# A change to a kernel

A Trainium2 kernel in raw Bass. Each change is traced through the code before it is run; then its result is given, and at the end why.

## The inputs

The reference program's inputs, by name, type and shape:

~~~text
L0_attn_x: float32 [1, 1024, 256]
L0_attn_w_qkv: float32 [256, 768]
L0_attn_w_out: float32 [256, 256]
L0_attn_decay_param: float32 [16]
L0_ffn_router_w: float32 [8, 256]
L0_ffn_w_gate_up: float32 [8, 256, 1024]
L0_ffn_w_down: float32 [8, 512, 256]
L0_ffn_shared_gate_up: float32 [256, 1024]
L0_ffn_shared_down: float32 [512, 256]
~~~

## The kernel

This version passes the check below.

~~~python
from contextlib import ExitStack
import concourse.bass as bass
from concourse import mybir
ALU = mybir.AluOpType
ACT = mybir.ActivationFunctionType
AX = mybir.AxisListType
F32 = mybir.dt.float32
F32R = mybir.dt.float32r
BF16 = mybir.dt.bfloat16
I32 = mybir.dt.int32
P = 128
HEADS = 16
EPS_LN = 1e-5
EPS_DEN = 1e-6
SLOTS = 144
HS = SLOTS // 2
WARM = 14
def build(nc, x, w_qkv, w_out, decay_param, router_w, w_gate_up, w_down, shared_gate_up, shared_down, out):
    _, T, D = x.shape
    E, _, F2 = w_gate_up.shape
    F = F2 // 2
    NT = T // P
    KC = D // P
    FC = F // P
    NH = T // 512
    TH = NT // NH
    HC = HEADS // KC
    HD = D // HEADS
    TILES = (T + E * (SLOTS - 1)) // SLOTS
    STEPS = (T - 1) // SLOTS
    ROWS = (TILES + 3) * SLOTS
    x_rows = x.rearrange("a (i p) d -> p (a i) d", p=P)
    out_rows = out.rearrange("a (i p) d -> p (a i) d", p=P)
    sorted_rows = nc.dram_tensor("sorted_rows", (ROWS, D), F32, kind="Internal").ap()
    rden_rows = nc.dram_tensor("rden_rows", (NT * D, P), F32, kind="Internal").ap()
    den_rows = nc.dram_tensor("den_rows", (NT * HEADS, P), F32, kind="Internal").ap()
    with ExitStack() as ctx:
        def sb(name, shape, dt):
            return ctx.enter_context(nc.sbuf_tensor(name, shape, dt))
        def sem(name):
            return ctx.enter_context(nc.semaphore(name))
        ident = sb("ident", [P, P], F32)
        before = sb("before", [P, P], BF16)
        ones = sb("ones", [P, P], BF16)
        nothing = sb("nothing", [P, P], BF16)
        eps = sb("eps", [P, 1], F32)
        root_eps = sb("root_eps", [P, 1], F32)
        head_of = sb("head_of", [P, KC, HEADS], F32)
        head_r = sb("head_r", [P, KC, HEADS], F32R)
        spread = sb("spread", [HEADS, KC, P], F32)
        em = sb("em", [P, E], F32)
        em_int = sb("em_int", [P, E], I32)
        steps_int = sb("steps_int", [P, E, STEPS + 1], I32)
        steps = sb("steps", [P, E, STEPS + 1], F32)
        restart = sb("restart", [P, E, NT], F32)
        ones8 = sb("ones8", [P, E], F32)
        ZK = 16
        ZW = ROWS * D // P // ZK
        zeros = sb("zeros", [P, ZW], F32)
        x_sb = sb("x_sb", [P, NT, D], F32)
        xn = sb("xn", [P, NT, D], F32)
        bn = sb("bn", [P, NT, 6], F32)
        mv = sb("mv", [P, NT, 2], F32)
        ve = sb("ve", [P, NT], F32)
        sd = sb("sd", [P, NT], F32)
        rs = sb("rs", [P, NT], F32)
        rt = sb("rt", [P, NT], F32)
        rstd = sb("rstd", [P, NT], F32)
        shift = sb("shift", [P, NT], F32)
        xT_hi = sb("xT_hi", [P, KC, T], F32R)
        xT_lo = sb("xT_lo", [P, KC, T], F32R)
        router = sb("router", [E, D], F32)
        rT = sb("rT", [P, KC, 2, E], F32R)
        logits = sb("logits", [P, E, NT], F32)
        top = sb("top", [P, NT], F32)
        is_top = sb("is_top", [P, E, NT], F32)
        cand = sb("cand", [P, E, NT], F32)
        first = sb("first", [P, NT], F32)
        chosen = sb("chosen", [P, E, NT], BF16)
        upto = sb("upto", [P, E, NT], F32)
        pos = sb("pos", [P, E, NT], F32)
        over = sb("over", [P, E, STEPS + 1], F32)
        tiles_of = sb("tiles_of", [P, E], F32)
        tiles_upto = sb("tiles_upto", [P, E], F32)
        base = sb("base", [P, E], F32)
        slot = sb("slot", [P, NT], F32)
        slot_row = sb("slot_row", [P, NT], I32)
        plan = sb("plan", [1, E], I32)
        gexp = sb("gexp", [P, NT], F32)
        gone = sb("gone", [P, NT], F32)
        gate = sb("gate", [P, NT], F32)
        wqkv = sb("wqkv", [P, KC, 3 * D], F32)
        wqkv_hi = sb("wqkv_hi", [P, KC, 3 * D], F32R)
        wqkv_lo = sb("wqkv_lo", [P, KC, 3 * D], F32R)
        wout = sb("wout", [P, KC, D], F32)
        dec_h = sb("dec_h", [HEADS, 1], F32)
        dec_in = sb("dec_in", [HEADS, 1], F32)
        dec_e = sb("dec_e", [HEADS, 1], F32)
        dec_1 = sb("dec_1", [HEADS, 1], F32)
        decay = sb("decay", [P, KC], F32)
        ez = sb("ez", [P, 2, 512], F32)
        rz = sb("rz", [P, 2, 512], F32)
        q_sb = sb("q_sb", [P, KC, T], F32)
        ksum = sb("ksum", [P, KC, T], F32)
        kvsum = sb("kvsum", [P, KC, T], F32)
        den = sb("den", [NT * HEADS, P], F32)
        rden = sb("rden", [NT * HEADS, P], F32)
        att_hi = sb("att_hi", [P, KC, T], F32R)
        att_lo = sb("att_lo", [P, KC, T], F32R)
        sgu = sb("sgu", [P, KC, F2], F32)
        sgu_hi = sb("sgu_hi", [P, KC, F2], F32R)
        sgu_lo = sb("sgu_lo", [P, KC, F2], F32R)
        sdn = sb("sdn", [P, FC, D], F32)
        hT_hi = [sb(f"hT_hi{n}", [P, FC, 512], F32R) for n in range(NH)]
        hT_lo = [sb(f"hT_lo{n}", [P, FC, 512], F32R) for n in range(NH)]
        gu = [sb(f"gu{p}", [P, KC, F2], F32) for p in range(2)]
        dn = [sb(f"dn{p}", [P, FC, D], F32) for p in range(2)]
        xgT = sb("xgT", [P, KC, SLOTS], F32)
        yT = sb("yT", [P, KC, SLOTS], F32)
        yrow = sb("yrow", [HS, 2, D], F32)
        early = wqkv[:, :, :].rearrange("p c n -> p (c n)")
        xg = early[0:HS, 0:2 * D].rearrange("p (j d) -> p j d", j=2)
        hr = early[:, 2 * D:2 * D + FC * SLOTS].rearrange("p (f s) -> p f s", f=FC)
        lrow = early[0:2 * E, 0:T].rearrange("p (n t) -> p n t", n=NH)
        second_hi = wqkv_hi[:, :, :].rearrange("p c n -> p (c n)")
        second_lo = wqkv_lo[:, :, :].rearrange("p c n -> p (c n)")
        sdn_hi = second_hi[:, 0:FC * D].rearrange("p (f d) -> p f d", f=FC)
        sdn_lo = second_lo[:, 0:FC * D].rearrange("p (f d) -> p f d", f=FC)
        wout_hi = second_hi[:, FC * D:(FC + KC) * D].rearrange("p (c d) -> p c d", c=KC)
        wout_lo = second_lo[:, FC * D:(FC + KC) * D].rearrange("p (c d) -> p c d", c=KC)
        h_sb = sgu[:, 0, :].rearrange("p (b t) -> p b t", b=2)
        den_h = sgu[0:HEADS, 1, :]
        qk_hi, qk_lo = att_hi, att_lo
        act_sb = rz
        silu_early = early[:, 2 * D:].rearrange("p (b t) -> p b t", b=2)
        def silu_of(k):
            return (act_sb if k == LAST else silu_early)[:, k % 2, :]
        rspread = ksum
        y_tok = q_sb[:, :, :].rearrange("p c (j d) -> p (c j) d", d=D)
        ps = ctx.enter_context(nc.psum_tensor("ps", [P, 8, 512], F32))
        ROUTE = 6
        logit_ps = ps[:, 7, 0:NT * 2 * E].rearrange("p (i h e) -> p e i h", h=2, e=E)
        rank_ps = ps[:, ROUTE, 128:128 + NT * E]
        count_ps = ps[:, ROUTE, 192:192 + NT * E]
        s_x = [sem(f"s_x{n}") for n in range(2 * NH)]
        s_router = sem("s_router")
        s_dec = sem("s_dec")
        s_decp = sem("s_decp")
        s_wk = sem("s_wk")
        s_wv = sem("s_wv")
        s_wq = sem("s_wq")
        s_wout = sem("s_wout")
        s_sgu = sem("s_sgu")
        s_sdn = sem("s_sdn")
        s_gu = [sem(f"s_gu{p}") for p in range(2)]
        s_dn = [sem(f"s_dn{p}") for p in range(2)]
        s_zero = sem("s_zero")
        s_const = sem("s_const")
        s_var = sem("s_var")
        s_sd = sem("s_sd")
        s_rstd = sem("s_rstd")
        s_xn = sem("s_xn")
        s_xna = sem("s_xna")
        s_xT = sem("s_xT")
        s_rT = sem("s_rT")
        s_rhi = sem("s_rhi")
        s_rlo = sem("s_rlo")
        s_xhi = sem("s_xhi")
        s_xlo = sem("s_xlo")
        s_lrow = sem("s_lrow")
        s_lcopy = sem("s_lcopy")
        s_logit = sem("s_logit")
        s_top = sem("s_top")
        s_gexp = sem("s_gexp")
        s_chosen = sem("s_chosen")
        s_rank = sem("s_rank")
        s_slot = sem("s_slot")
        s_plan = sem("s_plan")
        s_xs = sem("s_xs")
        s_scatter = sem("s_scatter")
        s_whk = sem("s_whk")
        s_whq = sem("s_whq")
        s_whv = sem("s_whv")
        s_wlk = sem("s_wlk")
        s_wlv = sem("s_wlv")
        s_wlq = sem("s_wlq")
        s_dece = sem("s_dece")
        s_dech = sem("s_dech")
        s_decay = sem("s_decay")
        s_relu = sem("s_relu")
        s_qkv = sem("s_qkv")
        s_er = sem("s_er")
        s_k = sem("s_k")
        s_kv = sem("s_kv")
        s_ks = sem("s_ks")
        s_kvs = sem("s_kvs")
        s_q = sem("s_q")
        s_qkv_sum = sem("s_qkv_sum")
        s_qk = sem("s_qk")
        s_qkh = sem("s_qkh")
        s_qkl = sem("s_qkl")
        s_den = sem("s_den")
        s_rden = sem("s_rden")
        s_denc = sem("s_denc")
        s_denst = sem("s_denst")
        s_denld = sem("s_denld")
        s_rdram = sem("s_rdram")
        s_spread = sem("s_spread")
        s_att = sem("s_att")
        s_atth = sem("s_atth")
        s_attl = sem("s_attl")
        s_shi = sem("s_shi")
        s_slo = sem("s_slo")
        s_phi = sem("s_phi")
        s_plo = sem("s_plo")
        s_sg = sem("s_sg")
        s_ss = sem("s_ss")
        s_sh = sem("s_sh")
        s_shh = sem("s_shh")
        s_shl = sem("s_shl")
        s_xg0 = sem("s_xg0")
        s_xg = sem("s_xg")
        s_xgT = sem("s_xgT")
        s_xgc = sem("s_xgc")
        s_gup = sem("s_gup")
        s_silu = sem("s_silu")
        s_hr = sem("s_hr")
        s_down = sem("s_down")
        s_yT = sem("s_yT")
        s_yback = sem("s_yback")
        s_yrow = sem("s_yrow")
        s_ystore = sem("s_ystore")
        s_stored = sem("s_stored")
        s_gather = [sem(f"s_gather{i}") for i in range(NT)]
        s_acc = sem("s_acc")
        s_sum = sem("s_sum")
        s_fin = sem("s_fin")
        s_out = sem("s_out")
        s_dve = sem("s_dve")
        block = ctx.enter_context(nc.Block())
        gu_dram = w_gate_up.rearrange("e (c p) n -> e p c n", p=P)
        dn_dram = w_down.rearrange("e (c p) n -> e p c n", p=P)
        LAST = NH * FC - 1
        gate_bank = [4, 0, 2, 4, 0, 2, 4, 2]
        den_bank = [7, 4]
        bank_user = {3: 0, 4: 1, 5: 2, 6: 3}
        def three(o, w_hi, w_lo, m_hi, m_lo, start, stop):
            nc.tensor.matmul(o, w_hi, m_hi, start=start, stop=False)
            nc.tensor.matmul(o, w_hi, m_lo, start=False, stop=False)
            return nc.tensor.matmul(o, w_lo, m_hi, start=False, stop=stop)
        @block.sync
        def _(sp):
            def x_load(n):
                two = slice(2 * n, 2 * n + 2)
                sp.dma_start(x_sb[:, two, :], x_rows[:, two, :]).then_inc(s_x[n], 16)
            def w_load(j, s_w):
                cols = slice(j * D, (j + 1) * D)
                sp.dma_start(wqkv[:, :, cols], w_qkv.rearrange("(c p) n -> p c n", p=P)[:, :, cols]).then_inc(s_w, 16)
            x_load(0)
            x_load(1)
            w_load(1, s_wk)
            sp.wait_ge(s_x[1], 16)
            w_load(2, s_wv)
            x_load(2)
            x_load(3)
            w_load(0, s_wq)
            sp.wait_ge(s_wq, 16)
            sp.dma_start(sgu[:, :, :], shared_gate_up.rearrange("(c p) n -> p c n", p=P)).then_inc(s_sgu, 16)
            sp.wait_ge(s_const, 1)
            sp.dma_start(sorted_rows.rearrange("r d -> (r d)").rearrange("(p k w) -> p k w", p=P, k=ZK),
                         zeros[:, :].unsqueeze(1).broadcast_to([P, ZK, ZW])).then_inc(s_zero, 16)
            sp.dma_start(sdn[:, :, :], shared_down.rearrange("(c p) n -> p c n", p=P)).then_inc(s_sdn, 16)
            sp.dma_start(wout[:, :, :], w_out.rearrange("(c p) n -> p c n", p=P)).then_inc(s_wout, 16)
            for e in range(2):
                sp.dma_start(gu[e][:, :, :], gu_dram[e]).then_inc(s_gu[e], 16)
                sp.dma_start(dn[e][:, :, :], dn_dram[e]).then_inc(s_dn[e], 16)
            ends = []
            def sorted_load(t):
                sp.dma_start(xg, sorted_rows[bass.ds(t * SLOTS + SLOTS, SLOTS), :].rearrange("(j p) d -> p j d", p=HS)).then_inc(s_xg, 16)
            def rows_of(e):
                ends.append(sp.value_load(plan[0:1, e:e + 1], min_val=e + 1, max_val=TILES))
                with sp.Fori(ends[e - 1] if e else 0, ends[e]) as t:
                    sp.wait_ge(s_xgT, t + 2)
                    sorted_load(t + 2)
            def refill(e):
                p = e % 2
                rows_of(e)
                done = ends[e]
                sp.wait_ge(s_gup, 2 * done)
                sp.dma_start(gu[p][:, :, :], gu_dram[e + 2]).then_inc(s_gu[p], 16)
                sp.wait_ge(s_down, done)
                sp.dma_start(dn[p][:, :, :], dn_dram[e + 2]).then_inc(s_dn[p], 16)
            sp.wait_ge(s_scatter, 16 * NT)
            sp.wait_ge(s_wlk, 1)
            sp.wait_ge(s_wlv, 1)
            sp.wait_ge(s_wlq, 1)
            sp.dma_start(xg, sorted_rows[SLOTS:2 * SLOTS, :].rearrange("(j p) d -> p j d", p=HS)).then_inc(s_xg0, 16)
            sp.wait_ge(s_plan, 1)
            sp.wait_ge(s_xgT, 1)
            sp.dma_start(xg, sorted_rows[2 * SLOTS:3 * SLOTS, :].rearrange("(j p) d -> p j d", p=HS)).then_inc(s_xg, 16)
            for e in range(4):
                refill(e)
            sp.wait_ge(s_rdram, 16)
            for c in range(KC):
                sp.dma_start(rspread[:, c, :].rearrange("p (i t) -> p i t", i=NT),
                             rden_rows.rearrange("(i c p) t -> c p i t", c=KC, p=P)[c]).then_inc(s_spread, 16)
            for e in range(4, E - 2):
                refill(e)
            for e in range(E - 2, E):
                rows_of(e)
            sp.wait_ge(s_xg, 16 * ends[7] + 16)
            for i in range(NT):
                sp.wait_ge(s_fin, i + 1)
                sp.dma_start(out_rows[:, i, :], x_sb[:, i, :]).then_inc(s_out, 16)
            sp.wait_ge(s_out, 16 * NT)
        @block.gpsimd
        def _(pool):
            pool.memset(eps[:, :], EPS_LN)
            pool.memset(zeros[:, :], 0.0).then_inc(s_const, 1)
            pool.memset(ident[:, :], 0.0).then_inc(s_const, 1)
            pool.memset(ones[:, :], 1.0).then_inc(s_const, 1)
            pool.memset(nothing[:, :], 0.0)
            pool.memset(head_of[:, :, :], 1.0).then_inc(s_const, 1)
            pool.memset(spread[:, :, :], 1.0).then_inc(s_const, 1)
            pool.wait_ge(s_const, 5)
            pool.affine_select(out=ident[:, :], in_=ident[:, :], compare_op=ALU.not_equal, fill=1.0,
                               base=0, pattern=[[-1, P]], channel_multiplier=1).then_inc(s_const, 1)
            pool.affine_select(out=before[:, :], in_=nothing[:, :], compare_op=ALU.is_gt, fill=-1.0,
                               base=0, pattern=[[1, P]], channel_multiplier=-1).then_inc(s_const, 1)
            pool.affine_select(out=head_of[:, :, :], in_=head_of[:, :, :], compare_op=ALU.is_ge, fill=0.0,
                               base=0, pattern=[[P, KC], [-HD, HEADS]], channel_multiplier=1).then_inc(s_const, 1)
            pool.affine_select(out=spread[:, :, :], in_=spread[:, :, :], compare_op=ALU.is_ge, fill=0.0,
                               base=0, pattern=[[P, KC], [1, P]], channel_multiplier=-HD).then_inc(s_const, 1)
            pool.wait_ge(s_const, 9)
            pool.affine_select(out=head_of[:, :, :], in_=head_of[:, :, :], compare_op=ALU.is_ge, fill=0.0,
                               base=HD - 1, pattern=[[-P, KC], [HD, HEADS]], channel_multiplier=-1).then_inc(s_const, 1)
            pool.affine_select(out=spread[:, :, :], in_=spread[:, :, :], compare_op=ALU.is_ge, fill=0.0,
                               base=HD - 1, pattern=[[-P, KC], [-1, P]], channel_multiplier=HD).then_inc(s_const, 1)
            pool.iota(em_int[:, :], pattern=[[1, E]], base=-E, channel_multiplier=0).then_inc(s_const, 1)
            pool.iota(steps_int[:, :, :], pattern=[[0, E], [SLOTS, STEPS + 1]], base=0,
                      channel_multiplier=0).then_inc(s_const, 1)
            pool.memset(restart[:, :, :], 1.0).then_inc(s_const, 1)
            pool.memset(ones8[:, :], 1.0).then_inc(s_const, 1)
            pool.memset(yT[:, :, :], 0.0).then_inc(s_yT, 1)
            pool.memset(yrow[:, :, :], 0.0).then_inc(s_yrow, 1)
            pool.wait_ge(s_const, 15)
            pool.memset(restart[:, :, 0:1], 0.0).then_inc(s_const, 1)
            pool.tensor_copy(em[:, :], em_int[:, :]).then_inc(s_const, 1)
            pool.tensor_copy(steps[:, :, 1:], steps_int[:, :, 1:]).then_inc(s_const, 1)
            pool.memset(steps[:, :, 0:1], -1.0).then_inc(s_const, 1)
            pool.tensor_copy(head_r[:, :, :], head_of[:, :, :]).then_inc(s_const, 1)
            pool.wait_ge(s_whq, 1)
            pool.tensor_tensor(wqkv_lo[:, :, 0:D], wqkv[:, :, 0:D], wqkv_hi[:, :, 0:D].bitcast(F32), ALU.subtract).then_inc(s_wlq, 1)
            pool.wait_ge(s_zero, 16)
            pool.wait_ge(s_yrow, 1)
            pool.dma_start(sorted_rows[0:SLOTS, :].rearrange("(j p) d -> p j d", p=HS), yrow[:, :, :]).then_inc(s_ystore, 16)
            pool.wait_ge(s_slot, 1)
            for i in range(NT):
                pool.wait_ge(s_xs, i + 1)
                pool.indirect_dma_start(sorted_rows, bass.IndirectOffsetOnAxis(ap=slot_row[:, i:i + 1], axis=0),
                                        xn[:, i, :], None).then_inc(s_scatter, 16)
            pool.wait_ge(s_plan, 1)
            total = pool.value_load(plan[0:1, E - 1:E], min_val=E, max_val=TILES)
            with pool.Fori(0, total) as t:
                pool.wait_ge(s_yrow, t + 2)
                pool.dma_start(sorted_rows[bass.ds(t * SLOTS, SLOTS), :].rearrange("(j p) d -> p j d", p=HS), yrow[:, :, :]).then_inc(s_ystore, 16)
            pool.wait_ge(s_yrow, total + 2)
            pool.dma_start(sorted_rows[bass.ds(total * SLOTS, SLOTS), :].rearrange("(j p) d -> p j d", p=HS), yrow[:, :, :]).then_inc(s_ystore, 16)
            pool.wait_ge(s_qkv_sum, KC)
            pool.wait_ge(s_ystore, 16 * total + 32)
            pool.sem_inc(s_stored, 1)
            pool.wait_ge(s_stored, 1)
            for i in range(NT):
                pool.indirect_dma_start(y_tok[:, i, :], None, sorted_rows,
                                        bass.IndirectOffsetOnAxis(ap=slot_row[:, i:i + 1], axis=0)).then_inc(s_gather[i], 16)
            for i in range(NT):
                pool.wait_ge(s_gather[i], 16)
        @block.scalar
        def _(act):
            A = nc.scalar.activation
            def norm(n):
                act.wait_ge(s_rstd, n + 1)
                for i in range(n * TH + (3, 2)[n], (n + 1) * TH):
                    A(xn[:, i, :], x_sb[:, i, :], ACT.Identity, scale=rstd[:, i:i + 1], bias=shift[:, i:i + 1]).then_inc(s_xna, 1)
            def x_hi(n):
                act.wait_ge(s_xT, TH * (n + 1))
                for c in range(KC):
                    A(xT_hi[:, c, n * 512:(n + 1) * 512], ps[:, 4 + c, :], ACT.Copy).then_inc(s_xhi, 1)
            act.dma_start(router[:, :], router_w).then_inc(s_router, 16)
            act.dma_start(dec_in[:, :], decay_param.rearrange("(h o) -> h o", o=1)).then_inc(s_dec, 16)
            act.wait_ge(s_const, 1)
            A(root_eps[:, :], eps[:, :], ACT.Sqrt)
            act.wait_ge(s_var, 1)
            A(sd[:, 0:TH], mv[:, 0:TH, 1], ACT.Sqrt, bias=eps[:, 0:1]).then_inc(s_sd, 1)
            act.wait_ge(s_wk, 16)
            A(wqkv_hi[:, :, D:2 * D], wqkv[:, :, D:2 * D], ACT.Copy).then_inc(s_whk, 1)
            norm(0)
            act.wait_ge(s_rT, 1)
            A(rT[:, :, 0, :], ps[:, 7, 0:KC * E].rearrange("p (c e) -> p c e", e=E), ACT.Copy).then_inc(s_rhi, 1)
            x_hi(0)
            act.wait_ge(s_wv, 16)
            A(wqkv_hi[:, :, 2 * D:3 * D], wqkv[:, :, 2 * D:3 * D], ACT.Copy).then_inc(s_whv, 1)
            act.wait_ge(s_wq, 16)
            A(wqkv_hi[:, :, 0:D], wqkv[:, :, 0:D], ACT.Copy).then_inc(s_whq, 1)
            act.wait_ge(s_var, 2)
            A(sd[:, TH:NT], mv[:, TH:NT, 1], ACT.Sqrt, bias=eps[:, 0:1]).then_inc(s_sd, 1)
            norm(1)
            act.wait_ge(s_dec, 16)
            A(dec_e[:, :], dec_in[:, :], ACT.Exp, scale=-1.0).then_inc(s_dece, 1)
            x_hi(1)
            def scale_tokens(tiles):
                act.wait_ge(s_xT, NT)
                act.wait_ge(s_slot, 1)
                for i in tiles:
                    A(xn[:, i, :], xn[:, i, :], ACT.Identity, scale=gate[:, i:i + 1]).then_inc(s_xs, 1)
            for a in range(2 * NH):
                for j, t in ((0, 3 * a), (1, 3 * a + 2)):
                    act.wait_ge(s_qkv, t + 1)
                    if a >= 1:
                        act.wait_ge((s_k, s_q)[j], a)
                    A(rz[:, j, :], ps[:, t % 4, :], ACT.Relu, scale=-1.0).then_inc(s_relu, 1)
                    act.wait_ge(s_relu, 2 * a + j + 1)
                    A(ez[:, j, :], rz[:, j, :], ACT.Exp, scale=-1.0).then_inc(s_er, 1)
                    if t == 2:
                        act.wait_ge(s_wlk, 1)
                        act.wait_ge(s_wlv, 1)
                        act.wait_ge(s_wlq, 1)
                        act.wait_ge(s_lrow, NH)
                        A(lrow[:, 1, :], ps[0:2 * E, ROUTE, :], ACT.Copy).then_inc(s_lcopy, 1)
                    if t in (2, 5):
                        c = t // 3
                        act.wait_ge(s_sgu, 16)
                        A(sgu_hi[:, c, :], sgu[:, c, :], ACT.Copy).then_inc(s_shi, 1)
                    if t == 5:
                        act.wait_ge(s_top, 1)
                        A(gexp[:, :], top[:, :], ACT.Exp, scale=-1.0).then_inc(s_gexp, 1)
                    if t in (8, 9):
                        scale_tokens({8: range(0, 3), 9: range(3, NT)}[t])
            def sorted_copy(done, bank):
                act.wait_ge(s_xgT, done)
                A(xgT[:, :, :], ps[:, bank, 0:KC * SLOTS].rearrange("p (c s) -> p c s", c=KC), ACT.Copy).then_inc(s_xgc, 1)
            def hidden_hi(k):
                act.wait_ge(s_sh, k + 1)
                A(hT_hi[k // FC][:, k % FC, :], h_sb[:, k % 2, :], ACT.Copy).then_inc(s_shh, 1)
            ends = []
            def read_end(e):
                ends.append(act.value_load(plan[0:1, e:e + 1], min_val=e + 1, max_val=TILES))
            def gate_silu(k):
                act.wait_ge(s_sg, 2 * k + 1)
                if k >= 2:
                    act.wait_ge(s_sh, k - 1)
                A(silu_of(k), ps[:, gate_bank[k], :], ACT.Silu).then_inc(s_ss, 1)
            act.wait_ge(s_plan, 1)
            for k in range(LAST):
                gate_silu(k)
                if k < 6:
                    read_end((0, 1, 2, 3, 6, 7)[k])
                if k == FC - 1:
                    act.wait_ge(s_sdn, 16)
                    A(sdn_hi, sdn[:, :, :], ACT.Copy).then_inc(s_phi, 1)
                if k == FC:
                    act.wait_ge(s_wout, 16)
                    A(wout_hi, wout[:, :, :], ACT.Copy).then_inc(s_phi, 1)
                if k == LAST - 1:
                    sorted_copy(1, 7)
                if k >= 1:
                    hidden_hi(k - 1)
            hidden_hi(LAST - 1)
            one_, two, three_, four, seven, total = ends
            def expert_tiles(begin, end):
                with act.Fori(begin, end) as t:
                    for h in range(2):
                        act.wait_ge(s_gup, 2 * t + (h + 1))
                        A(act_sb[:, h, 0:2 * SLOTS], ps[:, 2 * h, 0:2 * SLOTS], ACT.Silu).then_inc(s_silu, 1)
                    sorted_copy(t + 2, 4)
                    act.wait_ge(s_down, t + 1)
                    A(yT[:, :, :], ps[:, 5:7, 0:SLOTS], ACT.Copy).then_inc(s_yT, 1)
            def qk_high(n):
                act.wait_ge(s_qk, NH * KC)
                for c in range(KC):
                    A(qk_hi[:, c, n * 512:(n + 1) * 512], ksum[:, c, n * 512:(n + 1) * 512], ACT.Copy).then_inc(s_qkh, 1)
            def den_copy(n):
                act.wait_ge(s_den, n + 1)
                A(den_h[:, n * 512:(n + 1) * 512], ps[0:HEADS, den_bank[n], :], ACT.Copy).then_inc(s_denc, 1)
            expert_tiles(0, one_)
            qk_high(0)
            qk_high(1)
            expert_tiles(one_, two)
            den_copy(0)
            den_copy(1)
            act.wait_ge(s_denc, NH)
            act.dma_start(den_rows.rearrange("(i h) t -> h i t", h=HEADS), den_h.rearrange("h (i t) -> h i t", t=P)).then_inc(s_denst, 16)
            expert_tiles(two, three_)
            act.wait_ge(s_denst, 16)
            act.dma_start(den[:, :], den_rows).then_inc(s_denld, 16)
            expert_tiles(three_, four)
            act.wait_ge(s_rden, 1)
            act.dma_start(rden_rows.rearrange("(q d) t -> q d t", d=HD), rden[:, :].unsqueeze(1).broadcast_to([NT * HEADS, HD, P])).then_inc(s_rdram, 16)
            expert_tiles(four, seven)
            for c in range(KC):
                act.wait_ge(s_att, c + 1)
                A(att_hi[:, c, :], kvsum[:, c, :], ACT.Copy).then_inc(s_atth, 1)
            expert_tiles(seven, total)
            gate_silu(LAST)
            hidden_hi(LAST)
        @block.vector
        def _(dve):
            steps_done = [0]
            def mark(ins):
                steps_done[0] += 1
                ins.then_inc(s_dve, 1)
                return steps_done[0]
            def need(step):
                dve.wait_ge(s_dve, step)
            def link(ins):
                need(mark(ins))
            V = nc.vector
            def statistics(i):
                if i % 2 == 0:
                    dve.wait_ge(s_x[i // 2], 16)
                return V.bn_stats(bn[:, i, :], x_sb[:, i, :])
            def variances(n):
                for i in range(n * TH, (n + 1) * TH):
                    ins = V.bn_aggr(mv[:, i, :], bn[:, i, :])
                ins.then_inc(s_var, 1)
                dve.wait_ge(s_var, n + 1)
                h = slice(n * TH, (n + 1) * TH)
                V.tensor_scalar(ve[:, h], mv[:, h, 1], EPS_LN, None, ALU.add)
            def normalise(n):
                h = slice(n * TH, (n + 1) * TH)
                dve.wait_ge(s_sd, n + 1)
                link(V.reciprocal(rs[:, h], sd[:, h]))
                link(V.scalar_tensor_tensor(rt[:, h], rs[:, h], -0.5, rs[:, h], ALU.mult, ALU.mult))
                link(V.tensor_tensor(rt[:, h], rt[:, h], ve[:, h], ALU.mult))
                link(V.scalar_tensor_tensor(rstd[:, h], rt[:, h], 1.5, rs[:, h], ALU.add, ALU.mult))
                V.scalar_tensor_tensor(shift[:, h], mv[:, h, 0], -1.0, rstd[:, h], ALU.mult, ALU.mult).then_inc(s_rstd, 1)
                for i in range(n * TH, n * TH + (3, 2)[n]):
                    V.tensor_scalar(xn[:, i, :], x_sb[:, i, :], mv[:, i, 0:1], rstd[:, i:i + 1], ALU.subtract, ALU.mult).then_inc(s_xn, 1)
            def x_lo(n):
                cols = slice(n * 512, (n + 1) * 512)
                for c in range(KC):
                    dve.wait_ge(s_xhi, 2 * n + c + 1)
                    V.tensor_tensor(xT_lo[:, c, cols], ps[:, 4 + c, :], xT_hi[:, c, cols].bitcast(F32), ALU.subtract).then_inc(s_xlo, 1)
            def w_lo(j):
                cols = slice(j * D, (j + 1) * D)
                return V.tensor_tensor(wqkv_lo[:, :, cols], wqkv[:, :, cols], wqkv_hi[:, :, cols].bitcast(F32), ALU.subtract)
            em_b = em[:, :].unsqueeze(2).broadcast_to([P, E, NT])
            flat = "p e i -> p (e i)"
            def choose():
                dve.wait_ge(s_logit, 1)
                link(V.tensor_reduce(logits[:, :, :], logit_ps, AX.X, ALU.add))
                V.tensor_reduce(top[:, :], logits[:, :, :].rearrange("p e i -> p i e"), AX.X, ALU.max).then_inc(s_top, 1)
                dve.wait_ge(s_top, 1)
                link(V.tensor_tensor(is_top[:, :, :], logits[:, :, :], top[:, :].unsqueeze(1).broadcast_to([P, E, NT]), ALU.is_equal))
                dve.wait_ge(s_const, 19)
                link(V.tensor_tensor(cand[:, :, :], is_top[:, :, :], em_b, ALU.mult))
                link(V.tensor_reduce(first[:, :], cand[:, :, :].rearrange("p e i -> p i e"), AX.X, ALU.min))
                V.tensor_tensor(chosen[:, :, :], em_b, first[:, :].unsqueeze(1).broadcast_to([P, E, NT]), ALU.is_equal).then_inc(s_chosen, 1)
            def place():
                dve.wait_ge(s_rank, 1)
                up = mark(V.tensor_tensor_scan(upto[:, :, :].rearrange(flat), restart[:, :, :].rearrange(flat), count_ps, 0.0, ALU.mult, ALU.add))
                dve.wait_ge(s_gexp, 1)
                one = mark(V.tensor_scalar(gone[:, :], gexp[:, :], 1.0, None, ALU.add))
                need(up)
                more = mark(V.tensor_tensor(over[:, :, :], upto[:, :, NT - 1:NT].broadcast_to([P, E, STEPS + 1]), steps[:, :, :], ALU.is_gt))
                at = mark(V.tensor_tensor(pos[:, :, :].rearrange(flat), upto[:, :, :].rearrange(flat), rank_ps, ALU.add))
                need(more)
                own = mark(V.tensor_reduce(tiles_of[:, :], over[:, :, :], AX.X, ALU.add))
                need(one)
                V.reciprocal(gate[:, :], gone[:, :])
                need(own)
                link(V.tensor_tensor_scan(tiles_upto[:, :], ones8[:, :], tiles_of[:, :], 0.0, ALU.mult, ALU.add))
                link(V.tensor_tensor(base[:, :], tiles_upto[:, :], tiles_of[:, :], ALU.subtract))
                need(at)
                link(V.scalar_tensor_tensor(pos[:, :, :], base[:, :].unsqueeze(2).broadcast_to([P, E, NT]), float(SLOTS), pos[:, :, :], ALU.mult, ALU.add))
                link(V.tensor_tensor(pos[:, :, :], pos[:, :, :], chosen[:, :, :], ALU.mult))
                link(V.tensor_reduce(slot[:, :], pos[:, :, :].rearrange("p e i -> p i e"), AX.X, ALU.add))
                V.tensor_scalar(slot_row[:, :], slot[:, :], float(SLOTS), None, ALU.add).then_inc(s_slot, 1)
                V.tensor_copy(plan[:, :], tiles_upto[0:1, :]).then_inc(s_plan, 1)
            for i in range(TH):
                ins = statistics(i)
            link(ins)
            variances(0)
            normalise(0)
            dve.wait_ge(s_whk, 1)
            w_lo(1).then_inc(s_wlk, 1)
            for i in range(TH, TH + 2):
                statistics(i)
            x_lo(0)
            dve.wait_ge(s_rhi, 1)
            V.tensor_tensor(rT[:, :, 1, :], ps[:, 7, 0:KC * E].rearrange("p (c e) -> p c e", e=E),
                            rT[:, :, 0, :].bitcast(F32), ALU.subtract).then_inc(s_rlo, 1)
            dve.wait_ge(s_whv, 1)
            w_lo(2).then_inc(s_wlv, 1)
            for i in range(TH + 2, NT):
                ins = statistics(i)
            link(ins)
            variances(1)
            normalise(1)
            dve.wait_ge(s_dece, 1)
            link(V.tensor_scalar(dec_1[:, :], dec_e[:, :], 1.0, None, ALU.add))
            V.reciprocal(dec_h[:, :], dec_1[:, :]).then_inc(s_dech, 1)
            dve.wait_ge(s_wlk, 1)
            dve.wait_ge(s_wlv, 1)
            dve.wait_ge(s_wlq, 1)
            dve.wait_ge(s_lrow, 1)
            V.tensor_copy(lrow[:, 0, :], ps[0:2 * E, ROUTE, :]).then_inc(s_lcopy, 1)
            x_lo(1)
            def half(a):
                return a % 2, slice(a // 2 * 512, (a // 2 + 1) * 512)
            for a in range(2 * NH):
                c, cols = half(a)
                dve.wait_ge(s_er, 2 * a + 1)
                V.scalar_tensor_tensor(ksum[:, c, cols], ps[:, (3 * a) % 4, :], 1.0, ez[:, 0, :], ALU.add, ALU.max).then_inc(s_k, 1)
                dve.wait_ge(s_qkv, 3 * a + 2)
                dve.wait_ge(s_k, a + 1)
                V.tensor_tensor(kvsum[:, c, cols], ksum[:, c, cols], ps[:, (3 * a + 1) % 4, :], ALU.mult).then_inc(s_kv, 1)
                dve.wait_ge(s_er, 2 * a + 2)
                V.scalar_tensor_tensor(q_sb[:, c, cols], ps[:, (3 * a + 2) % 4, :], 1.0, ez[:, 1, :], ALU.add, ALU.max).then_inc(s_q, 1)
                if a == 0:
                    choose()
                if a == 1:
                    place()
                if a == KC:
                    for h in range(KC):
                        dve.wait_ge(s_shi, h + 1)
                        V.tensor_tensor(sgu_lo[:, h, :], sgu[:, h, :], sgu_hi[:, h, :].bitcast(F32), ALU.subtract).then_inc(s_slo, 1)
                    dve.wait_ge(s_decp, 1)
                    V.tensor_copy(decay[:, :], ps[:, 7, 256:256 + KC]).then_inc(s_decay, 1)
            def k_scan(a):
                c, cols = half(a)
                dve.wait_ge(s_kv, a + 1)
                dve.wait_ge(s_decay, 1)
                if a >= KC:
                    dve.wait_ge(s_ks, a - KC + 1)
                V.tensor_tensor_scan(ksum[:, c, cols], decay[:, c:c + 1].broadcast_to([P, 512]), ksum[:, c, cols],
                                     ksum[:, c, cols.start - 1:cols.start] if a >= KC else 0.0, ALU.mult, ALU.add).then_inc(s_ks, 1)
            def kv_scan(a):
                c, cols = half(a)
                dve.wait_ge(s_kv, a + 1)
                if a >= KC:
                    dve.wait_ge(s_kvs, a - KC + 1)
                V.tensor_tensor_scan(kvsum[:, c, cols], decay[:, c:c + 1].broadcast_to([P, 512]), kvsum[:, c, cols],
                                     kvsum[:, c, cols.start - 1:cols.start] if a >= KC else 0.0, ALU.mult, ALU.add).then_inc(s_kvs, 1)
            def q_ksum(a):
                c, cols = half(a)
                dve.wait_ge(s_ks, 2 * NH)
                dve.wait_ge(s_q, a + 1)
                V.tensor_tensor(ksum[:, c, cols], q_sb[:, c, cols], ksum[:, c, cols], ALU.mult).then_inc(s_qk, 1)
            def hidden_lo(k):
                dve.wait_ge(s_shh, k + 1)
                V.tensor_tensor(hT_lo[k // FC][:, k % FC, :], h_sb[:, k % 2, :], hT_hi[k // FC][:, k % FC, :].bitcast(F32), ALU.subtract).then_inc(s_shl, 1)
            ends = []
            def read_end(e):
                ends.append(dve.value_load(plan[0:1, e:e + 1], min_val=e + 1, max_val=TILES))
            def hidden(k):
                dve.wait_ge(s_ss, k + 1)
                dve.wait_ge(s_sg, 2 * k + 2)
                if k >= 2:
                    dve.wait_ge(s_shl, k - 1)
                V.tensor_tensor(h_sb[:, k % 2, :], silu_of(k), ps[:, gate_bank[k] + 1, :], ALU.mult).then_inc(s_sh, 1)
            dve.wait_ge(s_slo, KC)
            dve.wait_ge(s_plan, 1)
            for k in range(LAST):
                hidden(k)
                read_end((0, 1, 2, 3, 4, 6, 7)[k])
                if k < 2 * NH:
                    k_scan(k)
                elif k < 2 * NH + 2:
                    q_ksum(2 * (k - 2 * NH))
                    q_ksum(2 * (k - 2 * NH) + 1)
                if k >= 1:
                    hidden_lo(k - 1)
            hidden_lo(LAST - 1)
            def rows_copy(t):
                dve.wait_ge(s_yback, t + 1)
                dve.wait_ge(s_ystore, 16 * t + 16)
                V.tensor_copy(yrow[:, :, :].rearrange("p j d -> p (j d)"), ps[0:HS, 7, :]).then_inc(s_yrow, 1)
            one_, two, three_, four, five, seven, total = ends
            def expert_tiles(begin, end):
                with dve.Fori(begin, end) as t:
                    for h in range(2):
                        dve.wait_ge(s_silu, 2 * t + (h + 1))
                        V.tensor_tensor(hr[:, 2 * h:2 * h + 2, :].rearrange("p f s -> p (f s)"), act_sb[:, h, 0:2 * SLOTS],
                                        ps[:, 2 * h + 1, 0:2 * SLOTS], ALU.mult).then_inc(s_hr, 1)
                        if h == 0:
                            rows_copy(t)
            def qk_low(n):
                cols = slice(n * 512, (n + 1) * 512)
                for c in range(KC):
                    dve.wait_ge(s_qkh, n * KC + c + 1)
                    V.tensor_tensor(qk_lo[:, c, cols], ksum[:, c, cols], qk_hi[:, c, cols].bitcast(F32), ALU.subtract).then_inc(s_qkl, 1)
            expert_tiles(0, one_)
            kv_scan(0)
            kv_scan(1)
            expert_tiles(one_, two)
            qk_low(0)
            qk_low(1)
            expert_tiles(two, three_)
            kv_scan(2)
            kv_scan(3)
            expert_tiles(three_, four)
            dve.wait_ge(s_denld, 16)
            link(V.tensor_scalar(den[:, :], den[:, :], EPS_DEN, None, ALU.max))
            V.reciprocal(rden[:, :], den[:, :]).then_inc(s_rden, 1)
            dve.wait_ge(s_phi, 2)
            V.tensor_tensor(sdn_lo, sdn[:, :, :], sdn_hi.bitcast(F32), ALU.subtract).then_inc(s_plo, 1)
            expert_tiles(four, five)
            for c in range(KC):
                dve.wait_ge(s_kvs, 2 * NH)
                V.tensor_tensor(kvsum[:, c, :], q_sb[:, c, :], kvsum[:, c, :], ALU.mult).then_inc(s_qkv_sum, 1)
            V.tensor_tensor(wout_lo, wout[:, :, :], wout_hi.bitcast(F32), ALU.subtract).then_inc(s_plo, 1)
            expert_tiles(five, seven)
            dve.wait_ge(s_spread, 16 * KC)
            dve.wait_ge(s_qkv_sum, KC)
            for c in range(KC):
                V.tensor_tensor(kvsum[:, c, :], kvsum[:, c, :], rspread[:, c, :], ALU.mult).then_inc(s_att, 1)
            expert_tiles(seven, total)
            for c in range(KC):
                dve.wait_ge(s_atth, c + 1)
                V.tensor_tensor(att_lo[:, c, :], kvsum[:, c, :], att_hi[:, c, :].bitcast(F32), ALU.subtract).then_inc(s_attl, 1)
            rows_copy(total)
            hidden(LAST)
            hidden_lo(LAST)
            for i in range(NT):
                dve.wait_ge(s_gather[i], 16)
                V.tensor_tensor(x_sb[:, i, :], x_sb[:, i, :], y_tok[:, i, :], ALU.add).then_inc(s_sum, 1)
                dve.wait_ge(s_acc, i + 1)
                dve.wait_ge(s_sum, i + 1)
                V.tensor_tensor(x_sb[:, i, :], x_sb[:, i, :], ps[:, i, 0:D], ALU.add).then_inc(s_fin, 1)
        @block.tensor
        def _(pe):
            mm = nc.tensor.matmul
            tr = nc.tensor.transpose
            def transpose_tokens(n):
                for j in ((0, 3, 1, 2), (0, 1, 2, 3))[n]:
                    i = n * TH + j
                    if j < (3, 2)[n]:
                        pe.wait_ge(s_xn, 3 * n + j + 1)
                    else:
                        pe.wait_ge(s_xna, (1, j)[n])
                    if n and j == 0:
                        pe.wait_ge(s_xlo, 2)
                    for c in range(KC):
                        ins = tr(ps[:, 4 + c, j * P:(j + 1) * P], xn[:, i, c * P:(c + 1) * P], ident[:, :])
                    ins.then_inc(s_xT, 1)
            def router_logits(n):
                pe.wait_ge(s_rlo, 1)
                pe.wait_ge(s_xlo, 2 * n + 2)
                if n:
                    pe.wait_ge(s_lcopy, 1)
                cols = slice(n * 512, (n + 1) * 512)
                both = ps[0:2 * E, ROUTE, :]
                mm(both, rT[:, 0, :, :].rearrange("p h e -> p (h e)"), xT_hi[:, 0, cols], start=True, stop=False)
                for c in range(KC):
                    mm(both[0:E, :], rT[:, c, 0, :], xT_lo[:, c, cols], start=False, stop=False, skip_group_check=True)
                mm(both, rT[:, 1, :, :].rearrange("p h e -> p (h e)"), xT_hi[:, 1, cols], start=False, stop=True).then_inc(s_lrow, 1)
            def transpose_logits():
                pe.wait_ge(s_lcopy, NH)
                for i in range(NT):
                    n, j = i // TH, i % TH
                    ins = tr(ps[:, 7, i * 2 * E:(i + 1) * 2 * E], lrow[:, n, j * P:(j + 1) * P], ident[0:2 * E, 0:2 * E])
                ins.then_inc(s_logit, 1)
            def ranks():
                pe.wait_ge(s_chosen, 1)
                pick = chosen[:, :, :].rearrange("p e i -> p (e i)")
                mm(rank_ps, before[:, :], pick, start=True, stop=True)
                mm(count_ps, ones[:, :], pick, start=True, stop=True).then_inc(s_rank, 1)
            def qkv_tile(t):
                a, j = t // 3, (1, 2, 0)[t % 3]
                n, c = a // 2, a % 2
                if t == 0:
                    pe.wait_ge(s_whk, 1)
                elif t < 3:
                    pe.wait_ge((s_whv, s_whq)[t - 1], 1)
                if t:
                    pe.wait_ge(s_xlo, 2 * n + 2)
                if t >= 4:
                    u = t - 4
                    pe.wait_ge((s_k, s_kv, s_q)[u % 3], u // 3 + 1)
                rows = slice(n * 512, (n + 1) * 512)
                cols = slice(j * D + c * P, j * D + (c + 1) * P)
                o = ps[:, t % 4, :]
                def hi_hi():
                    for kc in range(KC):
                        if t == 0:
                            pe.wait_ge(s_xhi, kc + 1)
                        mm(o, wqkv_hi[:, kc, cols], xT_hi[:, kc, rows], start=(kc == 0), stop=False)
                def hi_lo(last):
                    for kc in range(KC):
                        if t == 0:
                            pe.wait_ge(s_xlo, kc + 1)
                        ins = mm(o, wqkv_hi[:, kc, cols], xT_lo[:, kc, rows], start=False, stop=last and kc == KC - 1)
                    return ins
                def lo_hi(last):
                    if t < 3:
                        pe.wait_ge((s_wlk, s_wlv, s_wlq)[t], 1)
                    for kc in range(KC):
                        ins = mm(o, wqkv_lo[:, kc, cols], xT_hi[:, kc, rows], start=False, stop=last and kc == KC - 1)
                    return ins
                hi_hi()
                if t == 0:
                    lo_hi(False)
                    ins = hi_lo(True)
                else:
                    hi_lo(False)
                    ins = lo_hi(True)
                ins.then_inc(s_qkv, 1)
            def shared_tile(k, u):
                n, f = k // FC, k % FC
                if k == 1:
                    pe.wait_ge((s_q, s_k)[u], (3, 4)[u])
                if k == 2:
                    pe.wait_ge((s_kv, s_q)[u], 4)
                if k in bank_user:
                    pe.wait_ge((s_ss, s_sh)[u], bank_user[k] + 1)
                for kc in range(KC):
                    if k == 0:
                        pe.wait_ge(s_slo, kc + 1)
                    if (k, u, kc) == (LAST - 1, 1, 1):
                        transpose_sorted(7, s_xg0, 16)
                    col = u * F + f * P
                    ins = three(ps[:, gate_bank[k] + u, :], sgu_hi[:, kc, col:col + P], sgu_lo[:, kc, col:col + P],
                                xT_hi[:, kc, n * 512:(n + 1) * 512], xT_lo[:, kc, n * 512:(n + 1) * 512], kc == 0, kc == KC - 1)
                ins.then_inc(s_sg, 1)
            def denominators(n, end):
                cols = slice(n * 512, (n + 1) * 512)
                pe.wait_ge((s_yrow, s_xgc)[n], end + 1)
                pe.wait_ge(s_qkl, KC * (n + 1))
                o = ps[0:HEADS, den_bank[n], :]
                for c in range(KC):
                    mm(o, head_r[:, c, :], qk_hi[:, c, cols], start=(c == 0), stop=False)
                    ins = mm(o, head_r[:, c, :], qk_lo[:, c, cols], start=False, stop=(c == KC - 1))
                ins.then_inc(s_den, 1)
            def transpose_sorted(bank, s_load, loaded):
                pe.wait_ge(s_load, loaded)
                for c in range(KC):
                    for j in range(2):
                        col = c * SLOTS + j * HS
                        ins = tr(ps[:, bank, col:col + HS], xg[:, j, c * P:(c + 1) * P], ident[0:HS, 0:HS])
                ins.then_inc(s_xgT, 1)
            def transpose_back(copied):
                pe.wait_ge(s_yT, copied)
                for c in range(KC):
                    for j in range(2):
                        ins = tr(ps[0:HS, 7, j * D + c * P:j * D + (c + 1) * P], yT[:, c, j * HS:(j + 1) * HS], ident[:, :])
                ins.then_inc(s_yback, 1)
            pe.wait_ge(s_const, 3)
            with pe.Fori(0, WARM) as _i:
                mm(ps[:, 0, :], ones[:, :], ones[:, :].unsqueeze(1).broadcast_to([P, 4, P]), start=True, stop=True)
            pe.wait_ge(s_const, 11)
            pe.wait_ge(s_router, 16)
            for c in range(KC):
                ins = tr(ps[:, 7, c * E:(c + 1) * E], router[:, c * P:(c + 1) * P], ident[0:E, 0:E])
            ins.then_inc(s_rT, 1)
            transpose_tokens(0)
            for t in range(3):
                qkv_tile(t)
            router_logits(0)
            transpose_tokens(1)
            qkv_tile(3)
            router_logits(1)
            qkv_tile(4)
            transpose_logits()
            qkv_tile(5)
            qkv_tile(6)
            ranks()
            pe.wait_ge(s_dech, 1)
            for c in range(KC):
                ins = mm(ps[:, 7, 256 + c:257 + c], spread[:, c, :], dec_h[:, :], start=True, stop=True)
            ins.then_inc(s_decp, 1)
            for t in range(7, 12):
                qkv_tile(t)
            ends = []
            def read_end():
                e = len(ends)
                ends.append(pe.value_load(plan[0:1, e:e + 1], min_val=e + 1, max_val=TILES))
            pe.wait_ge(s_plan, 1)
            for k in range(LAST):
                for u in range(2):
                    shared_tile(k, u)
                    if len(ends) < E:
                        read_end()
            pe.wait_ge(s_sh, LAST - 1)
            for e in range(E):
                p = e % 2
                pe.wait_ge(s_gu[p], 16 * (e // 2) + 16)
                with pe.Fori(ends[e - 1] if e else 0, ends[e]) as t:
                    pe.wait_ge(s_xgc, t + 1)
                    for h in range(2):
                        for u in range(2):
                            for f in (2 * h, 2 * h + 1):
                                for kc in range(KC):
                                    col = u * F + f * P
                                    ins = mm(ps[:, 2 * h + u, (f % 2) * SLOTS:(f % 2 + 1) * SLOTS],
                                             gu[p][:, kc, col:col + P], xgT[:, kc, :], start=(kc == 0), stop=(kc == KC - 1))
                        ins.then_inc(s_gup, 1)
                        if h == 0:
                            pe.wait_ge(s_yrow, t + 1)
                            if e == 2:
                                pe.wait_ge(s_denc, NH)
                            transpose_back(t + 1)
                    if e == 0:
                        pe.wait_ge(s_sh, LAST)
                    transpose_sorted(4, s_xg, 16 * t + 16)
                    pe.wait_ge(s_dn[p], 16 * (e // 2) + 16)
                    for h in range(2):
                        pe.wait_ge(s_hr, 2 * t + (h + 1))
                        for c in range(KC):
                            for f in (2 * h, 2 * h + 1):
                                ins = mm(ps[:, 5 + c, 0:SLOTS], dn[p][:, f, c * P:(c + 1) * P], hr[:, f, :],
                                         start=(f == 0), stop=(f == FC - 1))
                    ins.then_inc(s_down, 1)
                if e == 1:
                    for n in range(NH):
                        denominators(n, ends[e])
            total = ends[E - 1]
            def shared_down(i, fs):
                n, rows = i // TH, slice(i % TH * P, (i % TH + 1) * P)
                for f in fs:
                    three(ps[:, i, 0:D], hT_hi[n][:, f, rows], hT_lo[n][:, f, rows], sdn_hi[:, f, :], sdn_lo[:, f, :], f == 0, False)
            def attention_out(i):
                rows = slice(i * P, (i + 1) * P)
                for c in range(KC):
                    ins = three(ps[:, i, 0:D], att_hi[:, c, rows], att_lo[:, c, rows], wout_hi[:, c, :], wout_lo[:, c, :], False, c == KC - 1)
                ins.then_inc(s_acc, 1)
            shared_tile(LAST, 0)
            pe.wait_ge(s_yrow, total + 1)
            transpose_back(total + 1)
            shared_tile(LAST, 1)
            pe.wait_ge(s_shl, LAST)
            pe.wait_ge(s_plo, 1)
            for i in range(NT):
                if i == 2:
                    pe.wait_ge(s_sh, NH * FC)
                if i == 4:
                    pe.wait_ge(s_shl, NH * FC)
                    pe.wait_ge(s_xgc, total + 1)
                if i == 7:
                    pe.wait_ge(s_yrow, total + 2)
                shared_down(i, range(FC))
            pe.wait_ge(s_plo, 2)
            pe.wait_ge(s_attl, KC)
            for i in range(NT):
                attention_out(i)
_INS = ['L0_attn_x', 'L0_attn_w_qkv', 'L0_attn_w_out', 'L0_attn_decay_param', 'L0_ffn_router_w', 'L0_ffn_w_gate_up',
        'L0_ffn_w_down', 'L0_ffn_shared_gate_up', 'L0_ffn_shared_down']
_OUTS = [((1, 1024, 256), 'float32')]
def kernel(**inputs):
    import numpy as _np
    import concourse.bacc as _bacc
    from concourse import mybir as _mybir
    from concourse.bass_utils import run_bass_kernel_spmd as _run
    nc = _bacc.Bacc("TRN2", target_bir_lowering=False, num_devices=1)
    arrays, args = {}, []
    for name in _INS:
        a = _np.ascontiguousarray(inputs[name])
        arrays[f"in_{name}_dram"] = a
        args.append(nc.dram_tensor(f"in_{name}_dram", a.shape, _mybir.dt.from_np(a.dtype), kind="ExternalInput").ap())
    for i, (shape, dtype) in enumerate(_OUTS):
        dt = _mybir.dt.from_np(_np.dtype(dtype))
        args.append(nc.dram_tensor(f"out_{i}_dram", shape, dt, kind="ExternalOutput").ap())
    build(nc, *args)
    r = _run(nc, [arrays], core_ids=[0])
    return r.results[0]["out_0_dram"]
~~~

## The check

Each version is built for the chip and then run in the instruction-level simulator with its race detector on. The run must end, and the outputs must be finite and agree with the reference within bounds. A version can fail by a data race, a semaphore race, a deadlock, NaN or inf, wrong values, a read of memory that it has not written, or a refusal by the build. The simulator fills memory that was never written with NaN and refuses most reads of bytes that still belong to an earlier tile.

## Change 1, to the kernel above

~~~diff
--- before.py
+++ after.py
@@ -349,8 +349,6 @@
             pool.tensor_copy(steps[:, :, 1:], steps_int[:, :, 1:]).then_inc(s_const, 1)
             pool.memset(steps[:, :, 0:1], -1.0).then_inc(s_const, 1)
             pool.tensor_copy(head_r[:, :, :], head_of[:, :, :]).then_inc(s_const, 1)
-            pool.wait_ge(s_whq, 1)
-            pool.tensor_tensor(wqkv_lo[:, :, 0:D], wqkv[:, :, 0:D], wqkv_hi[:, :, 0:D].bitcast(F32), ALU.subtract).then_inc(s_wlq, 1)
             pool.wait_ge(s_zero, 16)
             pool.wait_ge(s_yrow, 1)
             pool.dma_start(sorted_rows[0:SLOTS, :].rearrange("(j p) d -> p j d", p=HS), yrow[:, :, :]).then_inc(s_ystore, 16)
@@ -592,6 +590,8 @@
                             rT[:, :, 0, :].bitcast(F32), ALU.subtract).then_inc(s_rlo, 1)
             dve.wait_ge(s_whv, 1)
             w_lo(2).then_inc(s_wlv, 1)
+            dve.wait_ge(s_whq, 1)
+            w_lo(0).then_inc(s_wlq, 1)
             for i in range(TH + 2, NT):
                 ins = statistics(i)
             link(ins)
~~~

### Trace

1. Hunk 1 (Pool) removes `pool.wait_ge(s_whq, 1)` and the subtract writing `wqkv_lo[:, :, 0:D]`, with its `s_wlq` increment. Hunk 2 (DVE) adds `dve.wait_ge(s_whq, 1)` and `w_lo(0).then_inc(s_wlq, 1)` after `w_lo(2)`, before the last statistics of the second half. Buffers: `wqkv`, `wqkv_hi`, `wqkv_lo`, columns 0 to 255. Semaphores: `s_whq`, `s_wlq`.

2. Is the new DVE operation the same computation? `w_lo(j)` uses `cols = slice(j * D, (j + 1) * D)`; with j=0 that is 0:256, the columns removed from Pool. Operands are SBUF, F32 or F32R bitcast to F32, all starting at partition 0. The Trainium skill's Vector engine page warns about two SBUF inputs starting in different quadrants; both start in quadrant 0 here. The operation is legal, and `wqkv_lo` is still filled under the same name.

3. Can DVE stall at `s_whq`? ACT increments it after `x_hi(0)`, `s_wv` and `s_wq`, ahead of `act.wait_ge(s_var, 2)`. `x_hi(0)` needs `s_xT` at 4, which PE reaches from `norm(0)` and `normalise(0)`, both earlier. SP issues `w_load(0, s_wq)` after waiting only on `s_x[1]`. DVE's second variances come after the new wait, but nothing before `s_whq` needs them. No cycle.

4. Who consumes `s_wlq`? PE in `lo_hi` at t=2, ACT at t=2, DVE before the first `lrow` copy, and SP before loading `xg` over `early`. There is still one increment and all wait for 1. ACT's later `sdn_hi` and `wout_hi` writes over `wqkv_hi` follow its `s_wlq` wait, so they follow DVE's read. The `lrow` and `xg` overwrites of `wqkv` are likewise covered. No second producer appears, so no semaphore race arises here.

5. What else did the removed Pool increment carry? It was the last compute operation on Pool, so its completion also published the operations before it. Counting `s_const`: five memsets give 5, four selects 9, two more selects and two iotas 13, `restart` and `ones8` 15, then `restart` column 16, `em` 17, `steps` copy 18, `steps` memset 19, `head_r` 20.

6. Which waits cover these? DVE's `dve.wait_ge(s_const, 19)` covers `restart`, `em`, `steps` and `ones8`. PE's largest is `pe.wait_ge(s_const, 11)`, covering `ident`, `before`, `ones` and `spread`. No wait asks for 20. Yet PE reads `head_r[:, c, :]` in `denominators` after expert 1. Before the change, PE's t=2 wait on `s_wlq` followed Pool's subtract, issued after `pool.tensor_copy(head_r[:, :, :], head_of[:, :, :])`. Now `s_wlq` comes from DVE, whose own `s_const` wait stops at 19 and comes later anyway.

7. Does another chain from Pool close this? `denominators(0, end)` waits `s_yrow` at end+1; DVE's `rows_copy` first waited on `s_ystore`, incremented by a Pool DMA issued after the `head_r` copy. The DMA's own precondition is `s_yrow` 1, posted by the `yrow` memset, before `head_r`. Issuing the DMA later shows only that the copy was issued earlier. The GPSIMD page says an instruction's completion gates what waits on its semaphore and does not hold back the next Pool instruction. The scatter chain through `s_scatter` and `s_xg0` has the same gap, and the `value_load` and `sem_inc` wait for no `head_r` completion. So the 20th increment reaches nobody, and the PE read at c=0 and c=1 is unordered with the write.

8. Did other Pool writes lose cover? `yT`: `transpose_back(1)` waits `s_yT` at 1 from its memset, then ACT writes after `s_down` 1. `yrow`: the Pool DMA waits `s_yrow` 1, and DVE's first `rows_copy` waits `s_ystore` 16. Both keep their own links. `zeros` is covered by SP's `s_const` wait. Only `head_r` is left.

9. The moved arithmetic is sound, free of cycles, and reaches its readers. The fault is the ordering lost with the removed Pool operation: Pool writes `head_r`, PE reads it in `denominators`, and no semaphore connects completion to read. In time the copy would finish long before, so values should be right, but a race detector should report it. The remaining doubt is whether the detector counts a Pool DMA's issue as following completion of earlier Pool compute. The forecast is a data race on `head_r`.

Verdict before the run: it fails with a data race (chance of passing: 27 in 100).

### Result

The version failed with a data race.

~~~text
RaceCondition: Single-core race (core 0)
READ(head_r) without proper synchronization with prior op WRITE(head_r) which is Pool instruction #29, but this READ is only synchronized with Pool instructions through #28.
Prior Instruction I-395 :  PL TensorCopy out=[dt.float32r@head_r_set:[[32, 128], [1, 32]]] in=[dt.float32@head_of_set:[[32, 128], [1, 32]]]  update:S[s_const]++1
Current Instruction I-1896 :  PE Matmult wait:S[s_qkl]>=2 out=[dt.float32@ps_set+3584:[[4096, 16], [1, 512]]] in=[dt.float32r@att_hi_set:[[2048, 128], [1, 512]], dt.float32r@head_r_set:[[32, 128], [1, 16]]] start_tensor_calc=True stop_tensor_calc=False tile_size=(128, 32) tile_position=(0, 0) 
~~~

## Trying a fix

Step 7 already found this fault. Pool instruction #29 is its `head_r` copy, the 20th `s_const` increment; the synchronisation reaches only #28. PE's `denominators` read, printed waiting on `s_qkl` at 2, needs `s_const` at 20. One wait before both calls supplies it.

~~~diff
--- before.py
+++ after.py
@@ -913,4 +913,5 @@
                     ins.then_inc(s_down, 1)
                 if e == 1:
+                    pe.wait_ge(s_const, 20)
                     for n in range(NH):
                         denominators(n, ends[e])
~~~

The new wait stands before all reads of `head_r` and is met only by the copy's own completion. The count of 20 is exact, and Pool needs nothing from PE to reach it, so no deadlock should arise. The moved subtract keeps its single `s_wlq` increment and its readers. A second lost ordering later in the kernel is the remaining risk; step 8's survey of the other Pool writes makes it small. Chance of passing: 94 in 100.

The patched version passed the check.

The run confirms that the wait for `s_const` at 20 closes the race on `head_r`, and that no second fault was hidden behind it; the patched version was not run on a chip. The patch cures the fault: the subtract stays on DVE and no overlap that the code needs is given up. Raising `pe.wait_ge(s_const, 11)` to 20 would also supply the order, but would hold PE's earlier work for it.

## Why change 1 failed

In the passing kernel, PE's `s_wlq` wait at t=2 protected the read: that increment came with the completion of a Pool subtract, which each Q7 core ran after its share of the copy, so the copy was complete too. The deciding rule comes from the message and agrees with the GPSIMD page: completion gates what waits on the instruction's own semaphore, and the mere issue of a later Pool DMA does not stand in for it. Whether stale bytes would ever be seen on a chip was not run.

The trace in hindsight. The forecast was right. Steps 5 to 7 decided it, and they hold. Step 7 names `s_yrow` at 1 as the DMA's precondition; the code also has `pool.wait_ge(s_zero, 16)`, which likewise says nothing of `head_r`. The message settles the doubt of step 9: the checker did not take the later Pool DMA as proof that the copy had completed. The patched version shows that a wait for the copy's own increment is enough. The claim that values would be right in the failing version is not tested by any run.

To carry over. When an operation that posts a semaphore moves from one engine to another, list the earlier writes on the old engine that its increment also published, and check that each reader on another engine still follows, directly or through other engines, a wait for the write's own count or for the completion of a later compute operation or an explicit drain on the old engine.
